# A change to a kernel

A Trainium2 kernel in raw Bass. Each change is traced through the code before it is run; then its result is given, and at the end why.

## The inputs

From the reference program:

~~~python
kernel_name = 'mk_decoder_postln_d1_seqx_r2_0cd444'
~~~

The reference program's inputs, by name, type and shape:

~~~text
x: float32 [8, 512, 512]
ctx_1024: float32 [8, 512, 512]
L0_attn_W: float32 [512, 1536]
L0_xattn_Wq: float32 [512, 1024]
L0_xattn_bq: float32 [1024]
L0_xattn_Wk: float32 [512, 1024]
L0_xattn_bk: float32 [1024]
L0_xattn_Wv: float32 [512, 1024]
L0_xattn_bv: float32 [1024]
L0_xattn_Wo: float32 [1024, 512]
L0_xattn_bo: float32 [512]
L0_ffn_cond: float32 [4, 2048, 256]
L0_ffn_mask: float32 [4, 2048]
L0_ffn_W_shared: float32 [512, 512]
L0_ffn_W_expert: float32 [512, 512]
L0_ffn_W_gate: float32 [512, 7]
L0_ffn_bias: float32 [512]
~~~

## The kernel

This version passes the check below. Parts that the changes do not touch are left out, as marked.

~~~python
from contextlib import ExitStack
import concourse.bass as bass
from concourse import mybir
F32 = mybir.dt.float32
F32R = mybir.dt.float32r
ALU = mybir.AluOpType
ACT = mybir.ActivationFunctionType
AX = mybir.AxisListType
P = 128
HI, LO = 0, 1
EPS = 1e-5
NEG = 9000000000000000.0
TERMS = ((HI, HI), (HI, LO), (LO, HI))
class Scope:
    def __init__(self, nc, ctx, stage):
        self.nc, self.ctx, self.stage = nc, ctx, stage
    def sb(self, name, shape, dt=F32):
        return self.ctx.enter_context(self.nc.sbuf_tensor(f"{self.stage}_{name}", shape, dt))
    def ps(self, name, shape):
        return self.ctx.enter_context(self.nc.psum_tensor(f"{self.stage}_{name}", shape, F32))
    def sem(self, name):
        return self.ctx.enter_context(self.nc.semaphore(f"{self.stage}_{name}"))
def as_f32(ap):
    return ap.bitcast(F32)
def three_pass(nc, out, stationary, moving, depth):
    last = (depth - 1, TERMS[-1])
    for k in range(depth):
        for s, m in TERMS:
            ins = nc.tensor.matmul(out, stationary(s, k), moving(m, k), start=(k == 0 and s == m == HI),
                                   stop=((k, (s, m)) == last))
    return ins
class Norm:
    def __init__(self, sc, T, D, name="norm", credit=0):
        self.T, self.D, self.credit = T, D, credit
# ... lines 35 to 37 left out
        self.summed, self.have_stat, self.step, self.have_var, self.have_std, self.normed, self.passed = (
            sc.sem(f"{name}_{n}") for n in ("summed", "have_stat", "step", "have_var", "have_std", "normed", "passed"))
    def link(self, nc, count, ins):
        count[0] = count[0] + 1
        ins.then_inc(self.step, 1)
# ... lines 43 to 80 left out
class Held:
    def __init__(self, sc, D):
        self.first, self.second, self.third = (sc.sb(f"{n}_buffer", [P, 2, 4, 512], F32R)
                                               for n in ("first", "second", "third"))
        self.wv_loaded, self.c_loaded = sc.sem("wv_loaded"), [sc.sem(f"c_loaded{k}") for k in range(D // P)]
        self.x_loaded = sc.sem("x1T_loaded")
    def begin_x2(self, sc, T, D):
        self.x2, self.bo = sc.sb("x2", [P, 2, T, D]), sc.sb("bo", [P, D])
        self.bo_loaded, self.ws_loaded, self.ws_hi, self.ws_lo = (sc.sem(n) for n in (
            "bo_loaded", "ws_loaded", "ws_hi", "ws_lo"))
        self.y_loaded = [sc.sem(f"y2_loaded{u}") for u in range(2)]
        self.norm2 = Norm(sc, T, D, "norm2")
def add_bo(nc, held, u, c):
    x2, T = held.x2[:, u, :, :], held.norm2.T
# ... lines 95 to 97 left out
def load_ctx(sp, held, cparts, b):
    for k, loaded in enumerate(held.c_loaded):
        n = 2 * held.second.shape[-1]
        sp.dma_start(as_f32(held.second[:, :, k, :]),
                     cparts[b, :, k * n:(k + 1) * n].rearrange("p (a n) -> p a n", a=2)).then_inc(loaded, 16)
def load_half(sp, dst, parts, h, loaded):
    pieces = dst.shape[2]
    for k in range(pieces):
        sp.dma_start(as_f32(dst[:, :, k, :]),
                     parts[h * pieces + k].rearrange("p (a n) -> p a n", a=2)).then_inc(loaded, 16)
def load_weights(nc, wqT, wkT, wv, xT, A, WV, xraw, xp, xT_loaded, x_hi, x_lo, D):
    T, K = D // P, xp.shape[2]
    with ExitStack() as ctx:
        sc = Scope(nc, ctx, "w")
# ... lines 112 to 114 left out
        loaded = [[sc.sem(f"loaded{w}{k}") for k in range(T)] for w in range(2)]
        (v_loaded, hi_done, lo_done, v_hi, v_lo, a_mm, a_hi, a_lo) = (sc.sem(n) for n in (
            "v_loaded", "hi_done", "lo_done", "v_hi", "v_lo", "a_mm", "a_hi", "a_lo"))
        with nc.Block() as block:
            @block.sync
            def _(sp):
                for k in range(T):
                    for w, src in enumerate((wqT, wkT)):
# ... lines 123 to 142 left out
            def _(dve):
                for k in range(T):
                    for w in range(2):
                        dve.wait_ge(hi_done, 2 * k + w + 1)
                        nc.vector.tensor_tensor(part[:, w, LO, k, :], raw[:, w, k, :], as_f32(part[:, w, HI, k, :]),
                                                ALU.subtract).then_inc(lo_done, 1)
                for k in range(K):
                    dve.wait_ge(x_hi, k + 1)
                    nc.vector.tensor_tensor(xp[:, LO, k, :], xraw[:, k, :], as_f32(xp[:, HI, k, :]),
                                            ALU.subtract).then_inc(x_lo, 1)
                for m in range(T):
                    dve.wait_ge(a_hi, m + 1)
                    nc.vector.scalar_tensor_tensor(out=A[:, LO, m, :], in0=pa[:, m, :], scalar=float(D) ** -0.5,
                                                   in1=as_f32(A[:, HI, m, :]), op0=ALU.mult,
                                                   op1=ALU.subtract).then_inc(a_lo, 1)
                for k in range(T):
                    dve.wait_ge(v_hi, k + 1)
                    nc.vector.tensor_tensor(WV[:, LO, k, :], raw[:, 2, k, :], as_f32(WV[:, HI, k, :]),
                                            ALU.subtract).then_inc(v_lo, 1)
            @block.tensor
            def _(pe):
                for k in range(T):
                    pe.wait_ge(lo_done, 2 * k + 2)
                    for m in range(T):
                        for s, r in TERMS:
                            ins = nc.tensor.matmul(pa[:, m, :], part[:, 0, s, k, m * P:(m + 1) * P],
                                                   part[:, 1, r, k, :], start=(k == 0 and s == r == HI),
                                                   stop=(k == T - 1 and (s, r) == TERMS[-1]))
                        if k == T - 1:
                            ins.then_inc(a_mm, 1)
def self_attention(nc, x, xT, ctxT, wpair, held, xraw, xT_loaded, x_hi, x_lo, ident, x1, xparts, cparts, wparts,
                   NB, S, D, QSCALE):
    T, K = S // P, D // P
    with ExitStack() as ctx:
        sc = Scope(nc, ctx, "s")
        A, WV, xp = held.first, held.second, held.third
        qp = sc.sb("qp", [P, 2, K, S], F32R)
        vp = sc.sb("vp", [P, 2, T, D], F32R)
        y = sc.sb("y", [P, T, D])
        x1t = sc.sb("x1t", [P, 2, K, S], F32R)
        strip = sc.sb("strip", [P, (2 * T - 1) * P])
        upper = sc.sb("upper", [P, T, S])
        ms = sc.sb("ms", [P, T, S])
        gone = sc.sb("gone", [P, T, S])
        prob = sc.sb("prob", [P, T, S])
        pt = sc.sb("pt", [P, 2, T, S], F32R)
        negmax, den, rden = sc.sb("negmax", [P, T]), sc.sb("den", [P, T]), sc.sb("rden", [P, T])
        NWP = len(wparts)
        assert K == NWP and D == S
        wraw = sc.sb("wraw", [P, NWP, D])
        wsp = sc.sb("wsp", [P, NWP, 2, D], F32R)
        proj, spsum = sc.ps("proj", [P, 2, 512]), sc.ps("score", [P, 2, 512])
# ... lines 195 to 198 left out
        ones_made, sum_mm, sum_copied, sum_added, lower = (sc.sem(n) for n in (
            "ones_made", "sum_mm", "sum_copied", "sum_added", "lower"))
        passed = sc.sem("passed")
        (x_loaded, q_mm, q_hi, q_lo, s_mm, v_mm, v_hi, v_lo, t_mm, pt_hi, pt_lo, av_mm,
         x1t_mm, x1t_hi, x1t_out, strip_step, cut, is_zero, masked, prob_exp, have_rden, prob_ready, y_stored,
         x1t_stored, base, w_loaded, w_scaled, w_hi, w_lo, w_stored, c_stored) = (sc.sem(n) for n in (
             "x_loaded", "q_mm", "q_hi", "q_lo", "s_mm", "v_mm", "v_hi", "v_lo",
# ... lines 206 to 219 left out
        with nc.Block() as block:
            @block.sync
            def _(sp):
                def load_xT(b):
                    sp.dma_start(xraw[:, :, :], xT[b].rearrange("(k p) n -> p k n", p=P)).then_inc(xT_loaded, 16)
                def store_x1T(b):
                    sp.wait_ge(x1t_out, K * b + K)
                    sp.dma_start(xparts[b], as_f32(x1t[:, :, :, :])).then_inc(x1t_stored, 16)
                def store_last_x1T():
                    b, dst = NB - 1, xparts[NB - 1].rearrange("p (a k n) -> p a k n", a=2, k=K)
                    for k in range(K):
                        sp.wait_ge(x1t_out, K * b + k + 1)
                        sp.dma_start(dst[:, :, k, :], as_f32(x1t[:, :, k, :])).then_inc(x1t_stored, 16)
                def load_ctx_round(b):
                    sp.dma_start(wraw[:, :, :], ctxT[b].rearrange("(k p) n -> p k n", p=P)).then_inc(w_loaded, 16)
                def store_ctx(b, n):
                    sp.wait_ge(w_lo, NWP * (n + 1))
                    sp.dma_start(cparts[b], as_f32(wsp[:, :, :, :])).then_inc(c_stored, 16)
                def body(b, first, last):
# ... lines 239 to 254 left out
                    for w, dst in enumerate(wparts):
                        sp.wait_ge(w_lo, NWP * weights_round(b, first) + w + 1)
                        sp.dma_start(dst[b], as_f32(wsp[:, w, :, :])).then_inc(w_stored, 16)
# ... lines 258 to 271 left out
                sp.dma_start(as_f32(held.third[:, :, :, :]), xparts[0]).then_inc(held.x_loaded, 16)
# ... lines 273 to 277 left out
            def _(pool):
# ... lines 279 to 284 left out
                def split_round(n, free, stored):
                    if free is not None:
                        pool.wait_ge(stored, free)
                    for w in range(NWP):
# ... lines 289 to 292 left out
                        nc.gpsimd.tensor_tensor(wsp[:, w, LO, :], wraw[:, w, :], as_f32(wsp[:, w, HI, :]),
# ... lines 294 to 317 left out
            def _(act):
# ... lines 319 to 323 left out
                def split_x(b):
                    act.wait_ge(xT_loaded, 16 * b + 16)
                    act.wait_ge(s_mm, T * b)
# ... lines 327 to 329 left out
                def body(b, first, last):
# ... lines 331 to 344 left out
                    for kind, i in V_ORDER:
# ... lines 346 to 351 left out
                        elif i == 0 and kind == "s":
                            act.wait_ge(sum_mm, (T - 1) * b + 1)
                            nc.scalar.copy(left_sum[:, :], spsum[:, 0, :]).then_inc(sum_copied, 1)
# ... lines 355 to 365 left out
            def _(dve):
# ... lines 367 to 370 left out
                def split_x(b, ks):
                    for k in ks:
                        dve.wait_ge(x_hi, K * b + k + 1)
                        nc.vector.tensor_tensor(xp[:, LO, k, :], xraw[:, k, :], as_f32(xp[:, HI, k, :]),
                                                ALU.subtract).then_inc(x_lo, 1)
                def q_tile(b, m):
                    dve.wait_ge(q_hi, K * b + m + 1)
                    nc.vector.tensor_tensor(qp[:, LO, m, :], proj[:, m % 2, :], as_f32(qp[:, HI, m, :]),
                                            ALU.subtract).then_inc(q_lo, 1)
                def x1_tile(b, k):
                    dve.wait_ge(x1t_hi, K * b + k + 1)
                    nc.vector.tensor_tensor(x1t[:, LO, k, :], tpsum[:, k % 2, :], as_f32(x1t[:, HI, k, :]),
                                            ALU.subtract).then_inc(x1t_out, 1)
                def cut_tile(b, i, first):
                    dve.wait_ge(s_mm, T * b + i + 1)
# ... lines 386 to 390 left out
                    nc.vector.tensor_tensor(upper[:, i, i * P:], spsum[:, i % 2, i * P:],
                                            strip[:, (T - 1) * P:(2 * T - 1 - i) * P], ALU.mult).then_inc(cut, 1)
                def left_part(b, j):
# ... lines 394 to 397 left out
                    if j:
                        nc.vector.tensor_tensor(left_sum[:, :], spsum[:, j % 2, :], left_sum[:, :],
# ... lines 400 to 408 left out
                def body(b, first, last):
# ... lines 410 to 433 left out
                    for kind, i in V_ORDER_DVE:
                        i = int(i)
                        if kind == "v":
                            dve.wait_ge(v_hi, T * b + i + 1)
                            nc.vector.tensor_tensor(vp[:, LO, i, :], proj[:, i % 2, :], as_f32(vp[:, HI, i, :]),
# ... lines 439 to 443 left out
                        else:
                            n = (i + 1) * P
                            dve.wait_ge(pt_hi, T * b + i + 1)
                            nc.vector.tensor_tensor(pt[:, LO, i, :n], tpsum[:, i % 2, :n], as_f32(pt[:, HI, i, :n]),
# ... lines 448 to 468 left out
            def _(pe):
# ... lines 470 to 490 left out
                def score_tile(b, i, first):
# ... lines 492 to 501 left out
                    three_pass(nc, spsum[:, i % 2, i * P:], queries, lambda h, k: xp[:, h, k, i * P:],
                               K).then_inc(s_mm, 1)
# ... lines 504 to 517 left out
                def value_sum(b, j):
# ... lines 519 to 525 left out
                    for m in (HI, LO):
                        ins = nc.tensor.matmul(spsum[:, j % 2, :], ones[:, :], vp[:, m, j, :], start=(m == HI),
                                               stop=(m == LO))
                    ins.then_inc(sum_mm, 1)
# ... lines 530 to 561 left out
def cross_attention(nc, y_steps, xparts, cparts, wqparts, wkparts, wvparts, woparts, bq, bk, bv, bo, WsT, held, ident,
                    NB, S, D, H, DK):
    T, K = S // P, D // P
    HALVES, HH = 2, H // 2
    GROUPS = HALVES * NB
    PAIRS = HH // 2
    CH = HH * DK
    TILES, AHEAD_S, AHEAD_P = T * HH, 5, 4
    assert 2 * DK == P and CH == 512 and S == 512 and PAIRS == 4 and T == 4 and GROUPS % 2 == 0
    SLOTS = ["V3", "O0", "K2", "Q2", "O1", "O2", "K3", "Q3", "O3", "V0+", "K0+", "Q0+", "V1+", "V2+", "K1+", "Q1+"]
    assert 2 * len(SLOTS) == TILES
    FIRST_AHEAD = SLOTS.index("V0+")
    MADE = [name for name in SLOTS if name[0] != "O"]
    AHEAD = MADE[MADE.index("V0+"):]
    def pieces(name):
        return 1 if name[0] == "V" else 2
    def made(g, name):
        return len(MADE) * g + len(AHEAD) + MADE.index(name) + 1
    def split(g, name, head=1):
        n = MADE.index(name)
        return (sum(map(pieces, MADE)) * g + sum(map(pieces, AHEAD)) + sum(map(pieces, MADE[:n + 1]))
                - (1 - head if name[0] != "V" else 0))
    def pair_slot(g, letter, j):
        return (g - 1, f"{letter}{j}+") if j < 2 else (g, f"{letter}{j}")
    def wait(eng, sem, n):
        if not (isinstance(n, int) and n <= 0):
            eng.wait_ge(sem, n)
    def groups(eng, body):
        body(0, 0, True, False)
        with eng.Fori(0, GROUPS // 2 - 1) as c:
            body(c * 2 + 1, 1, False, False)
            body(c * 2 + 2, 0, False, False)
        body(GROUPS - 1, 1, False, True)
    def ahead(g, t, last):
        return [(g, t)] if t < TILES else [] if last else [(g + 1, t - TILES)]
    def slot(t, first, last):
        name = SLOTS[t // 2]
        return None if (first and name[0] == "O") or (last and name[-1] == "+") else name
    def head_before(g, t, first):
        return [(g, t // T - 1)] if t else [] if first else [(g - 1, HH - 1)]
    with ExitStack() as ctx:
        sc = Scope(nc, ctx, "c")
        WV, cp, xp = held.first, held.second, held.third
        WO = sc.sb("WO", [P, 2, PAIRS, D], F32R)
# ... lines 606 to 611 stand in the diff
        opart, osum = sc.sb("opart", [P, S]), sc.sb("osum", [P, 2, S])
        op = sc.sb("op", [P, 2, PAIRS, S], F32R)
        y = sc.sb("y", [P, T, D])
        negmax, den, rden = sc.sb("negmax", [P, 2, T]), sc.sb("den", [P, 2, T]), sc.sb("rden", [P, 2, T])
        raw_b = [sc.sb("raw_bk", [P, H // 2]), sc.sb("raw_bq", [P, H // 2]), sc.sb("raw_bv", [DK, H])]
        bks, bqs, bvs = (sc.sb("bk", [P, GROUPS * PAIRS]), sc.sb("bq", [P, GROUPS * PAIRS]),
                         sc.sb("bv", [DK, GROUPS * HH]))
        projp, spsum = sc.ps("proj", [P, 2, 512]), sc.ps("score", [P, 2, 512])
        tpsum, opsum = sc.ps("turned", [P, 2, 512]), sc.ps("av", [P, 2, 512])
        (b_loaded, bias_ready, wk_loaded, wq_loaded, wo_loaded, wv_ready, wo_ready, proj_mm,
         proj_hi, proj_lo, s_mm, smax, p_exp, have_rden, p_ready, t_mm, pt_hi, pt_lo, av_mm, o_part, o_sum, op_hi,
         op_lo, wo_mm, wo_out, y_loaded, y_stored, passed) = (sc.sem(n) for n in (
             "b_loaded", "bias_ready", "wk_loaded", "wq_loaded", "wo_loaded", "wv_ready",
             "wo_ready", "proj_mm", "proj_hi", "proj_lo", "s_mm", "smax", "p_exp", "have_rden", "p_ready", "t_mm",
# ... lines 626 to 631 stand in the diff
            own, other = slice(0, DK), slice(DK, P)
            return (own, other) if e == 0 else (other, own)
        with nc.Block() as block:
            @block.sync
            def _(sp):
                def load_x(b):
                    sp.dma_start(as_f32(xp[:, :, :, :]), xparts[b]).then_inc(x_loaded, 16)
                def load_pair(dst, parts, pair, loaded):
                    sp.dma_start(as_f32(dst[:, :, :, :]), parts[pair]).then_inc(loaded, 16)
                def load_y(g):
                    sp.dma_start(y[:, :, :], y_steps[g].rearrange("(t p) d -> p t d", p=P)).then_inc(y_loaded, 16)
                def store_y(g):
                    sp.wait_ge(wo_out, T * g + T)
                    sp.dma_start(y_steps[g + NB].rearrange("(t p) d -> p t d", p=P), y[:, :, :]).then_inc(y_stored, 16)
                    sp.wait_ge(y_stored, 16 * g + 16)
                def load_x2(u):
                    sp.dma_start(held.x2[:, u, :, :], y_steps[2 * NB + u].rearrange(
                        "(t p) d -> p t d", p=P)).then_inc(held.y_loaded[u], 16)
                def double_k(g, name):
                    ring = int(name[1]) % 2
                    for e in range(2):
                        own, other = sides(e)
# ... lines 654 to 659 stand in the diff
                for dst, src in zip(raw_b, (bk, bq, bv)):
                    sp.dma_start(dst[:, :], src).then_inc(b_loaded, 16)
                load_pair(wq, wqparts, 0, wq_loaded)
                load_y(0)
                sp.dma_start(held.bo[:, :], bo.partition_broadcast(P)).then_inc(held.bo_loaded, 16)
                sp.wait_ge(proj_mm, made(-1, "K0+"))
                load_pair(wk, wkparts, 1, wk_loaded)
# ... lines 667 to 677 stand in the diff
                    if closes:
                        sp.wait_ge(proj_mm, made(g, "V3"))
                        if last:
                            load_x2(0)
                            sp.dma_start(held.x2[:, 1, :, :],
                                         WsT.rearrange("(k p) n -> p k n", p=P)).then_inc(held.ws_loaded, 16)
                        else:
                            load_half(sp, WV, wvparts, nh, wv_loaded)
                    for name, following in (("K2", (h, 3)), ("K3", (nh, 0))):
                        final = last and following[1] == 0
                        sp.wait_ge(proj_mm, made(g, name))
                        if not final:
                            load_pair(wk, wkparts, following[0] * PAIRS + following[1], wk_loaded)
                        if name == "K3" and not last:
                            load_ctx(sp, held, cparts, nb)
                        double_k(g, name)
# ... lines 694 to 699 stand in the diff
                        if closes:
                            sp.wait_ge(wv_loaded, 16 * K * (nh + 1))
                        sp.sem_inc(wv_ready, 1)
                    if not (opens and h == 0):
                        store_y(g - 1)
                        load_y(g)
                    if opens:
                        wait(sp, wo_mm, T * g)
                        load_half(sp, WO, woparts, h, wo_loaded)
                    if not last:
                        for name, j in (("K0+", 1), ("K1+", 2)):
                            sp.wait_ge(proj_mm, made(g, name))
                            load_pair(wk, wkparts, nh * PAIRS + j, wk_loaded)
# ... lines 713 to 718 stand in the diff
                for h in range(HALVES):
                    body(NB * h, 0, h, True, False)
                    with sp.Fori(1, NB - 1) as b:
                        body(b + NB * h, b, h, False, False)
                    body(NB * h + NB - 1, NB - 1, h, False, True)
                sp.wait_ge(held.ws_lo, K)
                load_x2(1)
                for i in range(T):
                    sp.wait_ge(wo_out, T * (GROUPS - 1) + i + 1)
                    sp.dma_start(y_steps[GROUPS - 1 + NB, i * P:(i + 1) * P, :], y[:, i, :]).then_inc(y_stored, 16)
                sp.wait_ge(y_stored, 16 * (GROUPS - 1 + T))
            @block.gpsimd
            def _(pool):
                def norm_tile(g, t):
                    n, i = divmod(t, T)
                    pool.wait_ge(have_rden, TILES * g + t + 1)
                    pool.sem_inc(passed, 1)
                    nc.gpsimd.tensor_scalar(prob[:, n % 2, i, :], prob[:, n % 2, i, :], rden[:, n % 2, i:i + 1], 1.0,
                                            ALU.mult, ALU.mult).then_inc(p_ready, 1)
                def split_hi(g, j):
                    pool.wait_ge(o_sum, HH * g + 2 * j + 2)
                    if j == 0:
                        wait(pool, wo_mm, T * g)
                    pool.sem_inc(passed, 1)
                    nc.gpsimd.tensor_scalar(op[:, HI, j, :], osum[:, j % 2, :], 1.0, 1.0, ALU.mult,
                                            ALU.mult).then_inc(op_hi, 1)
                def split_lo(g, j):
                    pool.wait_ge(op_hi, PAIRS * g + j + 1)
                    nc.gpsimd.tensor_tensor(op[:, LO, j, :], osum[:, j % 2, :], as_f32(op[:, HI, j, :]),
                                            ALU.subtract).then_inc(op_lo, 1)
                SPLIT_AT = {18: 0, 20: 1, 25: 2}
                def body(g, u, first, last):
                    for t in range(TILES):
                        if t == 1 and not first:
                            split_hi(g - 1, PAIRS - 1)
                            split_lo(g - 1, PAIRS - 1)
                        for tile in ahead(g, t + AHEAD_P, last):
                            norm_tile(*tile)
# ... lines 757 to 766 left out
                split_hi(GROUPS - 1, PAIRS - 1)
                split_lo(GROUPS - 1, PAIRS - 1)
            @block.scalar
            def _(act):
                def exp_tile(g, t):
                    n, i = divmod(t, T)
                    head = HH * g + n
                    act.wait_ge(smax, T * head + i + 1)
                    if i == 0:
                        wait(act, t_mm, T * head - T)
                    nc.scalar.activation(prob[:, n % 2, i, :], spsum[:, i % 2, :], ACT.Exp,
                                         bias=negmax[:, n % 2, i:i + 1], scale=1.0,
                                         accum_out=den[:, n % 2, i:i + 1]).then_inc(p_exp, 1)
                def proj_hi_part(g, name, u):
# ... lines 781 to 783 left out
                    if name[0] == "V":
                        if j == 0:
                            wait(act, av_mm, TILES * (G - 1))
                        ring = 1 - u if name[-1] == "+" else u
                        nc.scalar.copy(vs[:, ring, j, :, 0:DK],
                                       bank.rearrange("p (h d) -> p h d", d=DK)).then_inc(proj_hi, 1)
                        return
                    bias = bks if name[0] == "K" else bqs
                    wait(act, s_mm, T * (HH * G + 2 * j - 2))
                    for e in range(2):
                        rows = sides(e)[0]
                        dst = ks[rows, j % 2, e, HI, :] if name[0] == "K" else qs[rows, j % 2, e, :]
                        nc.scalar.activation(dst, bank[rows, :], ACT.Identity,
                                             bias=bias[rows, bass.ds(G * PAIRS + j, 1)], scale=1.0).then_inc(proj_hi, 1)
                def pt_tile(g, t):
                    act.wait_ge(t_mm, TILES * g + t + 1)
                    wait(act, av_mm, TILES * g + t - 1)
                    nc.scalar.copy(pt[:, t % 2, HI, :], tpsum[:, t % 2, :]).then_inc(pt_hi, 1)
                def o_first(g, n):
                    head = HH * g + n
                    act.wait_ge(av_mm, T * head + T)
                    wait(act, o_sum, head - 1)
                    nc.scalar.activation(opart[sides(n % 2)[0], :], opsum[0:DK, n % 2, :], ACT.Identity,
                                         bias=bvs[:, bass.ds(head, 1)], scale=1.0).then_inc(o_part, 1)
                def body(g, u, first, last):
                    for t in range(TILES):
                        for tile in ahead(g, t + AHEAD_P, last):
                            exp_tile(*tile)
                        pt_tile(g, t)
                        if t % T == 0:
                            for head in head_before(g, t, first):
                                o_first(*head)
# ... lines 816 to 835 left out
            def _(dve):
                def max_tile(g, t):
                    n, i = divmod(t, T)
                    dve.wait_ge(s_mm, TILES * g + t + 1)
                    nc.vector.tensor_reduce(negmax[:, n % 2, i:i + 1], spsum[:, i % 2, :], AX.X, ALU.max,
                                            negate=True).then_inc(smax, 1)
                def recip(g, t):
                    n, i = divmod(t, T)
                    dve.wait_ge(p_exp, TILES * g + t + 1)
                    nc.vector.reciprocal(rden[:, n % 2, i:i + 1], den[:, n % 2, i:i + 1]).then_inc(have_rden, 1)
                def proj_lo_part(g, name, u, heads=(0, 1)):
                    bank, j = projp[:, SLOTS.index(name) % 2, :], int(name[1])
                    G = g + 1 if name[-1] == "+" else g
                    if name[0] == "V":
                        ring = 1 - u if name[-1] == "+" else u
                        dve.wait_ge(proj_hi, split(g, name))
                        nc.vector.tensor_tensor(vs[:, ring, j, :, DK:], bank.rearrange("p (h d) -> p h d", d=DK),
                                                as_f32(vs[:, ring, j, :, 0:DK]), ALU.subtract).then_inc(proj_lo, 1)
                        return
                    bias = bks if name[0] == "K" else bqs
                    for e in heads:
                        rows, other = sides(e)
                        dve.wait_ge(proj_hi, split(g, name, e))
                        if name[0] == "K":
                            hi, lo = ks[rows, j % 2, e, HI, :], ks[rows, j % 2, e, LO, :]
                        else:
                            hi, lo = qs[rows, j % 2, e, :], qs[other, j % 2, e, :]
                        nc.vector.scalar_tensor_tensor(out=lo, in0=bank[rows, :],
                                                       scalar=bias[rows, bass.ds(G * PAIRS + j, 1)], in1=as_f32(hi),
                                                       op0=ALU.add, op1=ALU.subtract).then_inc(proj_lo, 1)
                def add_out(g, name):
                    i = int(name[1])
                    if i == 0:
                        dve.wait_ge(y_loaded, 16 * g)
                    dve.wait_ge(wo_mm, T * (g - 1) + i + 1)
                    nc.vector.tensor_tensor(y[:, i, :], projp[:, SLOTS.index(name) % 2, :], y[:, i, :],
                                            ALU.add).then_inc(wo_out, 1)
                def pt_tile(g, t):
                    dve.wait_ge(pt_hi, TILES * g + t + 1)
                    nc.vector.tensor_tensor(pt[:, t % 2, LO, :], tpsum[:, t % 2, :], as_f32(pt[:, t % 2, HI, :]),
                                            ALU.subtract).then_inc(pt_lo, 1)
                def o_second(g, n):
                    head = HH * g + n
                    dve.wait_ge(o_part, head + 1)
                    wait(dve, op_lo, PAIRS * g + n // 2 - 1)
                    rows = sides(n % 2)[0]
                    nc.vector.tensor_tensor(osum[rows, n // 2 % 2, :], opsum[DK:P, n % 2, :], opart[rows, :],
                                            ALU.add).then_inc(o_sum, 1)
                def finish_slot(g, u, t, first, last):
                    if t < 2:
                        return proj_lo_part(g - 1, SLOTS[-1], 1 - u, (t,))
                    name = slot(t - 2, first, last)
                    if name and name[0] in "KQ":
                        proj_lo_part(g, name, u, (t % 2,))
                    elif name and t % 2 == 0:
# ... lines 891 to 904 stand in the diff
                            nc.vector.tensor_tensor(held.third[:, LO, k, :], held.x2[:, 1, k, :],
                                                    as_f32(held.third[:, HI, k, :]), ALU.subtract).then_inc(held.ws_lo, 1)
                        pt_tile(g, t)
                dve.wait_ge(b_loaded, 48)
                for raw, dst, scale in zip(raw_b, (bks, bqs, bvs), (1.0, float(NB) ** -0.5, 1.0)):
                    halves = dst[:, :].rearrange("p (h b j) -> p h b j", h=HALVES, b=NB)
                    for b in range(NB):
                        nc.vector.tensor_scalar(halves[:, :, b, :], raw[:, :].rearrange("p (h j) -> p h j", h=HALVES),
                                                scale, None, ALU.mult).then_inc(bias_ready, 1)
                dve.wait_ge(bias_ready, 3 * NB)
                for name in AHEAD:
                    if name != AHEAD[-1]:
                        proj_lo_part(-1, name, 1)
                    if name == "V2+":
                        for t in range(2):
                            max_tile(0, t)
                for t in range(2, AHEAD_S):
                    max_tile(0, t)
                    recip(0, t - 2)
                recip(0, AHEAD_P - 1)
                groups(dve, body)
                o_second(GROUPS - 1, HH - 1)
                x2, norm2 = held.x2[:, 0, :, :], held.norm2
                for i in range(T):
                    norm2.stats(nc, 0, i, x2)
                add_out(GROUPS, "O0")
                norm2.variance(nc, 0)
                add_out(GROUPS, "O1")
                norm2.inverse(nc, 0)
                norm2.scale(nc, x2, x2)
                add_out(GROUPS, "O2")
                add_out(GROUPS, "O3")
            @block.tensor
            def _(pe):
                def bank_free(g, name, first, before=True):
                    s = SLOTS.index(name) - 2
                    if first and s >= 0 and SLOTS[s][0] == "O":
                        s -= 2
                    if s < 0:
                        g, s = g - 1, s + len(SLOTS)
                    if SLOTS[s][0] == "O":
                        pe.wait_ge(wo_out, T * (g - 1) + int(SLOTS[s][1]) + 1)
                    else:
                        pe.wait_ge(proj_lo, split(g, SLOTS[s]))
                def project(g, name, u, part=0, parts=1):
                    G, j = (g + 1 if name[-1] == "+" else g), int(name[1])
                    out = projp[:, SLOTS.index(name) % 2, :]
                    mms = [(k, s, m) for k in range(K) for s, m in TERMS]
                    lo, hi = part * len(mms) // parts, (part + 1) * len(mms) // parts
                    if part == 0:
                        if name == "V0+":
                            pe.wait_ge(wv_ready, G + 1)
                        if name[0] == "K":
                            pe.wait_ge(wk_loaded, 16 * (PAIRS * G + j + 1))
                        if name[0] == "Q":
                            pe.wait_ge(wq_loaded, 16 * (PAIRS * G + j + 1))
                        if name == "Q0+":
                            pe.wait_ge(x_loaded, 16 * G + 16)
                        if name == "O0":
                            pe.wait_ge(wo_ready, g)
                    for n, (k, s, m) in enumerate(mms[lo:hi], lo):
                        if name == "V0+" and n % len(TERMS) == 0:
                            pe.wait_ge(c_loaded[k], 16 * G + 16)
                        if name[0] == "K":
                            l, r = wk[:, s, k, :], cp[:, m, k, :]
                        elif name[0] == "Q":
                            l, r = wq[:, s, k, :], xp[:, m, k, :]
                        elif name[0] == "V":
                            l, r = cp[:, s, k, j * P:(j + 1) * P], WV[:, m, k, :]
                        else:
                            if j == 0 and n % len(TERMS) == 0:
                                pe.wait_ge(op_lo, PAIRS * (g - 1) + k + 1)
                            l, r = op[:, s, k, j * P:(j + 1) * P], WO[:, m, k, :]
# ... lines 978 to 994 stand in the diff
                    wait(pe, pt_lo, T * head + k - 1)
                    for i in range(T):
                        if k == 0:
                            pe.wait_ge(p_ready, T * head + i + 1)
                        ins = nc.tensor.transpose(tpsum[:, k % 2, i * P:(i + 1) * P],
                                                  prob[:, n % 2, i, k * P:(k + 1) * P], ident[:, :])
                    ins.then_inc(t_mm, 1)
                def values(g, t, u):
                    n, k = divmod(t, T)
                    head = HH * g + n
                    if k == 0:
                        wait(pe, o_sum, head - 1)
                    if n == 0:
                        pe.wait_ge(proj_lo, split(g, "V3") if k == T - 1 else split(g - 1, f"V{k}+"))
                    pe.wait_ge(pt_lo, T * head + k + 1)
                    for m in (HI, LO):
                        ins = nc.tensor.matmul(opsum[:, n % 2, :], vs[:, u, k, n, :], pt[:, k % 2, m, :],
                                               start=(k == 0 and m == HI), stop=(k == T - 1 and m == LO))
# ... lines 1013 to 1025 stand in the diff
                        elif not first:
                            values(g - 1, TILES - 1, 1 - u)
                for name in AHEAD:
                    if SLOTS.index(name) >= FIRST_AHEAD + 2:
# ... lines 1030 to 1039 stand in the diff
                    if i >= 2:
                        pe.wait_ge(wo_out, T * (GROUPS - 1) + i - 1)
                    project(GROUPS, f"O{i}", 0)
def feed_forward(nc, y_in, WeT, Wg, bias, held, ident, out, NB, S, D, NG):
    T, K, RING = S // P, D // P, 2
    SHARED, EXPERT = 0, 1
    PAD = 8
    assert NB % RING == 0 and T == 4 and K == 4 and NG < PAD
    with ExitStack() as ctx:
        sc = Scope(nc, ctx, "f")
        x2, raw = held.x2, sc.sb("raw", [P, K, D])
        W = [held.third, sc.sb("We", [P, 2, K, D], F32R)]
        graw, G = sc.sb("graw", [P, K, P]), sc.sb("G", [P, 2, K, P], F32R)
        bias_all = sc.sb("bias", [P, D])
        x2T = sc.sb("x2T", [P, RING, 2, K, S], F32R)
        z = sc.sb("z", [P, RING, T, D])
        logitT = sc.sb("logitT", [P, S])
        e = sc.sb("e", [P, T, PAD])
        gneg, den = sc.sb("gneg", [P, T]), sc.sb("den", [P, T])
        best = sc.sb("best", [P, T, PAD])
        total, route, weight = sc.sb("total", [P, T]), sc.sb("route", [P, 2, T]), sc.sb("weight", [P, T])
        prod = sc.ps("prod", [P, RING, 2, D])
        turned = sc.ps("turned", [P, 2, S])
        gateT, logit = sc.ps("gateT", [P, S]), sc.ps("logit", [P, T, P])
        (we_loaded, g_zero, g_loaded, w_hi, w_lo, b_loaded, xb_made, t_mm, x2_hi, x2_lo, gate_mm, gate_out, lt_mm,
         g_max, e_done, e_pad, w_step, w_done, prod_mm, z_mid) = (sc.sem(n) for n in (
             "we_loaded", "g_zero", "g_loaded", "w_hi", "w_lo", "b_loaded", "xb_made", "t_mm", "x2_hi", "x2_lo", "gate_mm",
             "gate_out", "lt_mm", "g_max", "e_done", "e_pad", "w_step", "w_done", "prod_mm", "z_mid"))
        ranked, passed = sc.sem("ranked"), sc.sem("passed")
        y_loaded, z_stored = held.y_loaded, [sc.sem(f"z_stored{u}") for u in range(RING)]
        WEIGHT_STEPS = 1 + T + 4
        CREDIT = 16
        norm2, norm3 = held.norm2, Norm(sc, T, D, "norm3", credit=CREDIT)
        def done(n):
            return n + CREDIT
        def batches(eng, step):
            if NB > RING:
                with eng.Fori(0, NB // RING - 1) as c:
# ... lines 1078 to 1081 left out
        with nc.Block() as block:
# ... lines 1083 to 1160 left out
            def _(dve):
# ... lines 1162 to 1166 left out
                def turn_lo(b, u):
                    for k in range(K):
                        dve.wait_ge(x2_hi, K * b + k + 1)
                        v.tensor_tensor(x2T[:, u, LO, k, :], turned[:, k % 2, :], as_f32(x2T[:, u, HI, k, :]),
# ... lines 1171 to 1174 left out
                def route_weights(b):
                    count = [WEIGHT_STEPS * b]
                    def link(ins):
                        count[0] = count[0] + 1
                        ins.then_inc(w_step, 1)
# ... lines 1180 to 1206 left out
                v.tensor_tensor(G[:, LO, :, :], graw[:, :, :], as_f32(G[:, HI, :, :]), ALU.subtract).then_inc(w_lo, 1)
                for k in range(K):
                    dve.wait_ge(w_hi, k + 2)
                    v.tensor_tensor(W[EXPERT][:, LO, k, :], raw[:, k, :], as_f32(W[EXPERT][:, HI, k, :]),
# ... lines 1211 to 1235 left out
            def _(pe):
                pe.sem_inc(lt_mm, CREDIT)
                pe.sem_inc(prod_mm, CREDIT)
                def turn(b, u, ks):
                    pe.wait_ge(norm2.normed, T * b + T)
                    for k in ks:
# ... lines 1242 to 1283 left out
def decoder_layer(nc, x, xT, ctxT, wqT, wkT, wv, wpair, bq, bk, bv, bo, WsT, WeT, Wg, bias, out):
    NB, S, D = x.shape
    NPAIR, (DK, H) = wpair.shape[0], bv.shape
    y_steps = nc.dram_tensor("y_steps_scratch", [3 * NB, S, D], F32).ap()
    xparts, cparts = (nc.dram_tensor(f"{n}_scratch", [NB, P, 2 * (D // P) * S], F32).ap() for n in ("x1T", "ctxT"))
    wparts = [nc.dram_tensor(f"{n}_scratch", [NPAIR, P, 2 * D], F32).ap() for n in ("wq", "wk", "wv", "wo")]
    with ExitStack() as ctx:
        sc = Scope(nc, ctx, "all")
        ident = sc.sb("ident", [P, P])
        made = sc.sem("ident_made")
        with nc.Block() as block:
            @block.gpsimd
            def _(pool):
                nc.gpsimd.memset(ident[:, :], 0.0).then_inc(made, 1)
                pool.wait_ge(made, 1)
                nc.gpsimd.affine_select(out=ident[:, :], in_=ident[:, :], compare_op=ALU.not_equal, fill=1.0, base=0,
                                        pattern=[[-1, P]], channel_multiplier=1).then_inc(made, 1)
        held = Held(sc, D)
        with ExitStack() as first_half:
            sx = Scope(nc, first_half, "x")
            xraw = sx.sb("raw", [P, D // P, S])
            xT_loaded, x_hi, x_lo = (sx.sem(n) for n in ("T_loaded", "hi", "lo"))
            load_weights(nc, wqT, wkT, wv, xT, held.first, held.second, xraw, held.third, xT_loaded, x_hi, x_lo, D)
            self_attention(nc, x, xT, ctxT, wpair, held, xraw, xT_loaded, x_hi, x_lo, ident, y_steps, xparts, cparts,
                           wparts, NB, S, D, float(NB) ** -0.5)
        held.begin_x2(sc, S // P, D)
        cross_attention(nc, y_steps, xparts, cparts, *wparts, bq, bk, bv, bo, WsT, held, ident, NB, S, D, H, DK)
        feed_forward(nc, y_steps[2 * NB:3 * NB], WeT, Wg, bias, held, ident, out, NB, S, D, Wg.shape[1])
def kernel(x, ctx_1024, L0_attn_W, L0_xattn_Wq, L0_xattn_bq, L0_xattn_Wk, L0_xattn_bk, L0_xattn_Wv, L0_xattn_bv,
           L0_xattn_Wo, L0_xattn_bo, L0_ffn_cond, L0_ffn_mask, L0_ffn_W_shared, L0_ffn_W_expert, L0_ffn_W_gate,
           L0_ffn_bias):
    import numpy as np
    import concourse.bacc as bacc
    from concourse.bass_utils import run_bass_kernel_spmd
    D, H, DK = x.shape[2], 16, 64
    K, PAIRS = D // P, H * DK // P
    def pair_columns(w):
        return w.reshape(K, P, PAIRS, P).transpose(2, 1, 0, 3).reshape(PAIRS, P, K * P)
    W, Wq, Wk, Wv, Wo = (np.asarray(a) for a in (L0_attn_W, L0_xattn_Wq, L0_xattn_Wk, L0_xattn_Wv, L0_xattn_Wo))
    halves = Wv.reshape(K, P, 2, Wv.shape[1] // 2).transpose(2, 0, 1, 3).reshape(PAIRS, P, Wv.shape[1] // 2)
    arrays = {
        "x": np.asarray(x), "xT": np.asarray(x).transpose(0, 2, 1), "ctxT": np.asarray(ctx_1024).transpose(0, 2, 1),
        "wqT": W[:, :D].T, "wkT": W[:, D:2 * D].T, "wv": W[:, 2 * D:],
        "wpair": np.stack([pair_columns(Wq), pair_columns(Wk), halves, Wo.reshape(PAIRS, P, D)], axis=1),
        "bq": np.asarray(L0_xattn_bq).reshape(PAIRS, P).T, "bk": np.asarray(L0_xattn_bk).reshape(PAIRS, P).T,
        "bv": np.asarray(L0_xattn_bv).reshape(H, DK).T, "bo": np.asarray(L0_xattn_bo).reshape(1, D),
# ... lines 1330 to 1336 stand in the diff
    decoder_layer(nc, *args)
    return run_bass_kernel_spmd(nc, [arrays], core_ids=[0]).results[0]["out"]
~~~

## The check

Each version is built for the chip and then run in the instruction-level simulator with its race detector on. The run must end, and the outputs must be finite and agree with the reference within bounds. A version can fail by a data race, a semaphore race, a deadlock, NaN or inf, wrong values, a read of memory that it has not written, or a refusal by the build. The simulator fills memory that was never written with NaN and refuses most reads of bytes that still belong to an earlier tile. The race detector takes semaphore waits and drains, with what follows from them, as order. Queue order serves between TensorE's matmuls and transposes, except in the row-tile case below; on another engine it does not order a compute instruction's write after an earlier compute instruction's read, whatever the distance. It also counts as data races, when nothing orders them, two engines on one PSUM bank and 32-partition quadrant, reads included; two matmuls from different row tiles of one tiling mode into one bank and quadrant; and two Pool instructions in which different Q7 cores both read or both write the same 16 partitions, the cores being counted from each operand's start partition. A wait on an engine's compute instruction covers its earlier compute instructions. Most reads of SBUF or PSUM bytes last written under another tensor's name are refused, padding included.

## Change 1, to the kernel above

~~~diff
--- before.py
+++ after.py
@@ -606,6 +606,7 @@
         wk, wq = sc.sb("wk", [P, 2, K, P], F32R), sc.sb("wq", [P, 2, K, P], F32R)
         qs = sc.sb("qs", [P, 2, 2, S], F32R)
         ks = sc.sb("ks", [P, 2, 2, 2, S], F32R)
+        qd = sc.sb("qd", [P, 2, 2, S], F32R)
         vs = sc.sb("vs", [P, 2, T, HH, 2 * DK], F32R)
         prob = sc.sb("prob", [P, 2, T, S])
         pt = sc.sb("pt", [P, 2, 2, S], F32R)
@@ -626,6 +627,7 @@
              "pt_hi", "pt_lo", "av_mm", "o_part", "o_sum", "op_hi", "op_lo", "wo_mm", "wo_out", "y_loaded", "y_stored",
              "passed"))
         k_doubled = [sc.sem(f"k_doubled{n}") for n in range(2)]
+        q_doubled = [[sc.sem(f"q_doubled{n}{r}") for r in range(2)] for n in range(2)]
         wv_loaded, c_loaded, x_loaded = held.wv_loaded, held.c_loaded, held.x_loaded
         WS_AT = [TILES - 10 + 2 * k for k in range(K)]
         def sides(e):
@@ -654,6 +656,13 @@
                         sp.wait_ge(proj_lo, split(g, name, e))
                         sp.dma_start(as_f32(ks[other, ring, e, :, :]),
                                      as_f32(ks[own, ring, e, :, :])).then_inc(k_doubled[e], 16)
+                def double_q(g, name):
+                    ring = int(name[1]) % 2
+                    for e in range(2):
+                        own, other = sides(e)
+                        sp.wait_ge(proj_hi, split(g, name, e))
+                        sp.dma_start(as_f32(qd[other, ring, e, :]),
+                                     as_f32(qs[own, ring, e, :])).then_inc(q_doubled[e][ring], 16)
                 sp.wait_ge(wv_loaded, 16 * K)
                 sp.sem_inc(wv_ready, 1)
                 load_pair(wk, wkparts, 0, wk_loaded)
@@ -667,11 +676,13 @@
                 double_k(-1, "K0+")
                 sp.wait_ge(proj_mm, made(-1, "Q0+"))
                 load_pair(wq, wqparts, 1, wq_loaded)
+                double_q(-1, "Q0+")
                 sp.wait_ge(proj_mm, made(-1, "K1+"))
                 load_pair(wk, wkparts, 2, wk_loaded)
                 double_k(-1, "K1+")
                 sp.wait_ge(proj_mm, made(-1, "Q1+"))
                 load_pair(wq, wqparts, 2, wq_loaded)
+                double_q(-1, "Q1+")
                 def body(g, b, h, opens, closes):
                     last = closes and h == HALVES - 1
                     nb, nh = (0, h + 1) if closes else (b + 1, h)
@@ -694,6 +705,7 @@
                         if not final:
                             sp.wait_ge(proj_mm, made(g, "Q" + name[1]))
                             load_pair(wq, wqparts, following[0] * PAIRS + following[1], wq_loaded)
+                        double_q(g, "Q" + name[1])
                         if name == "K3" and not last:
                             load_x(nb)
                     if not last:
@@ -713,6 +725,7 @@
                             double_k(g, name)
                             sp.wait_ge(proj_mm, made(g, "Q" + name[1:]))
                             load_pair(wq, wqparts, nh * PAIRS + j, wq_loaded)
+                            double_q(g, "Q" + name[1:])
                     if opens:
                         sp.wait_ge(wo_loaded, 16 * K * (h + 1))
                     sp.sem_inc(wo_ready, 1)
@@ -891,14 +904,18 @@
                         add_out(g, name) if name[0] == "O" else proj_lo_part(g, name, u)
                 def body(g, u, first, last):
                     for t in range(TILES):
-                        for tile in ahead(g, t + AHEAD_S, last):
-                            max_tile(*tile)
+                        if t % 2 == 0:
+                            for tile in ahead(g, t + AHEAD_S, last):
+                                max_tile(*tile)
                         finish_slot(g, u, t, first, last)
                         if t % T == 1:
                             for head in head_before(g, t - 1, first):
                                 o_second(*head)
                         for tile in ahead(g, t + AHEAD_P, last):
                             recip(*tile)
+                        if t % 2 == 1:
+                            for tile in ahead(g, t + AHEAD_S, last):
+                                max_tile(*tile)
                         if last and t - 1 in WS_AT:
                             k = WS_AT.index(t - 1)
                             dve.wait_ge(held.ws_hi, k + 1)
@@ -978,17 +995,22 @@
                         ins = nc.tensor.matmul(out, l, r, start=(n == 0), stop=(n == len(mms) - 1))
                     if part == parts - 1:
                         ins.then_inc(wo_mm if name[0] == "O" else proj_mm, 1)
-                def scores(g, t):
+                def score_pair(g, t):
                     n, i = divmod(t, T)
                     head, j, e = HH * g + n, n // 2, n % 2
+                    own, other = sides(e)
                     if i == 0:
                         pe.wait_ge(proj_lo, split(*pair_slot(g, "Q", j), e))
                         pe.wait_ge(k_doubled[e], 16 * (PAIRS * g + j + 1))
-                    wait(pe, p_exp, T * head + i - 1)
-                    for m in (HI, LO):
-                        ins = nc.tensor.matmul(spsum[:, i % 2, :], qs[:, j % 2, e, i * P:(i + 1) * P],
-                                               ks[:, j % 2, e, m, :], start=(m == HI), stop=(m == LO))
-                    ins.then_inc(s_mm, 1)
+                    for d in range(2):
+                        wait(pe, p_exp, T * head + i + d - 1)
+                        nc.tensor.matmul(spsum[:, d, :], qs[:, j % 2, e, (i + d) * P:(i + d + 1) * P],
+                                         ks[:, j % 2, e, HI, :], start=True, stop=False)
+                    if i == 0:
+                        pe.wait_ge(q_doubled[e][j % 2], 16 * (PAIRS // 2 * g + j // 2 + 1))
+                    for d, (q, rows) in enumerate(((qs, own), (qd, other))):
+                        nc.tensor.matmul(spsum[:, d, :], q[rows, j % 2, e, (i + d) * P:(i + d + 1) * P],
+                                         ks[rows, j % 2, e, LO, :], start=False, stop=True).then_inc(s_mm, 1)
                 def turn(g, t):
                     n, k = divmod(t, T)
                     head = HH * g + n
@@ -1013,13 +1035,14 @@
                     ins.then_inc(av_mm, 1)
                 def body(g, u, first, last):
                     for t in range(TILES):
-                        for tile in ahead(g, t + AHEAD_S, last):
-                            scores(*tile)
                         name = slot(t, first, last)
                         if name:
                             if t % 2 == 0:
                                 bank_free(g, name, first)
                             project(g, name, u, t % 2, 2)
+                        if t % 2 == 1:
+                            for tile in ahead(g, t + AHEAD_S, last):
+                                score_pair(*tile)
                         turn(g, t)
                         if t:
                             values(g, t - 1, u)
@@ -1030,10 +1053,9 @@
                         bank_free(-1, name, False)
                     project(-1, name, 1)
                     if name == "V2+":
-                        for t in range(2):
-                            scores(0, t)
-                for t in range(2, AHEAD_S):
-                    scores(0, t)
+                        score_pair(0, 0)
+                for t in range(2, AHEAD_S, 2):
+                    score_pair(0, t)
                 groups(pe, body)
                 values(GROUPS - 1, TILES - 1, 1)
                 for i in range(T):
@@ -1330,7 +1352,7 @@
         "WsT": np.asarray(L0_ffn_W_shared).T, "WeT": np.asarray(L0_ffn_W_expert).T,
         "Wg": np.asarray(L0_ffn_W_gate), "bias": np.asarray(L0_ffn_bias).reshape(1, D)}
     arrays = {f"in_{name}": np.ascontiguousarray(a) for name, a in arrays.items()}
-    nc = bacc.Bacc("TRN2", target_bir_lowering=False, num_devices=1)
+    nc = bacc.Bacc("TRN2", target_bir_lowering=False, num_devices=1, dynamic_dma_scratch_size=1024)
     args = [nc.dram_tensor(name, a.shape, mybir.dt.from_np(a.dtype), kind="ExternalInput").ap()
             for name, a in arrays.items()]
     args.append(nc.dram_tensor("out", x.shape, F32, kind="ExternalOutput").ap())
~~~

### Trace

1. Hunks in order.
- Adds SBUF `qd` [P,2,2,S] F32R.
- Adds four semaphores `q_doubled[e][ring]`.
- Adds `double_q` on SP: waits on `proj_hi`, copies `qs[own, ring, e]` to `qd[other, ring, e]`.
- Calls it in the prologue for "Q0+" and "Q1+".
- Calls it in the body for "Q2" and "Q3", outside `if not final`.
- Calls it in the body for "Q0+" and "Q1+".
- DVE body: `max_tile` runs first on even t and after `recip` on odd t.
- `scores` becomes `score_pair`: two HI matmuls into `spsum` banks 0 and 1, then two 64-row LO matmuls.
- PE body: `score_pair` moves to odd t, after `project`.
- PE prologue: pairs (0,0), (0,2), (0,4).
- `dynamic_dma_scratch_size=1024`.

2. Space, KiB per partition, in `cross_attention`. Outer: `ident` 0.5, held buffers 48, `x2` 16, `bo` 2, giving 66.5. Inner: `WO` 16, `wk`+`wq` 8, `qs` 8, `ks` 16, `qd` 8, `vs` 32, `prob` 16, `pt` 8, `opart` 2, `osum` 4, `op` 16, `y` 8, giving 142. The biases need NB and the `norm2` buffers are left out; with NB = 8 the biases are near 1.1. The total is about 210. The Trainium skill, "SBUF — State Buffer", gives 224 active with 16 reserved; a scratch of 1 leaves 223. The printed DMAs are all on SP, so the small scratch carries no printed load.

3. Values. `qs[:, ring, e]` holds Q hi on `own` rows and Q lo on `other` rows; `ks[other]` is a DMA copy of `ks[own]`. The full-row HI matmul gives (Qhi+Qlo)·Khi. The LO matmul for d=0 uses `qs[own]`·`ks[own, LO]` = Qhi·Klo. For d=1 it uses `qd[other]` (Q hi copy) against `ks[other, LO]`. Only lo·lo is dropped, as in `TERMS`. Each bank has one `start=True` over all 128 partitions and one accumulate. Only `qd[other]` is read, and `double_q` writes exactly those rows.

4. Tile coverage on PE. Odd t gives tiles t+5: t=1 gives (g,6), t=25 gives (g,30), t=27, 29, 31 give (g+1,0), (g+1,2), (g+1,4). The prologue gives 0, 2, 4. Every even tile appears once, i is 0 or 2, and `s_mm` rises twice per pair in tile order. In the last group `ahead` returns nothing from t=27.

5. `q_doubled` counts. For (e, ring) the increments come once per pair j with j%2 = ring, two per group. The wait is 16·(2g + j//2 + 1): g=0, j=0 gives 16; j=2 gives 32; g=1, j=0 gives 48. Can the next DMA fill an earlier count? The copy for j+2 waits on `proj_hi`, whose ACT write waits `s_mm >= T*(HH*G+2(j+2)-2)`, which covers all scores of pair j on that ring. PE has therefore passed the earlier wait before the next increment, and the same chain orders the `qd` overwrite after its readers. In the `final` case the `proj_mm` wait for Q3 is skipped, but `proj_hi` itself covers the data.

6. Row tiles. The LO matmuls of one pair use rows 0–63 and 64–127 into different banks. The next pair's HI matmul into bank d waits on `p_exp` for the tile before, which follows `smax` and `s_mm` of that bank's LO matmul. For e changing 0 to 1, bank 0 sees row tile 0 then row tile 64, separated by that chain. Within a pair, the HI matmul (128 rows) and the LO matmul (64 rows) share a bank under queue order; they are of different tiling modes, which the check's rule does not count.

7. Bank reuse against readers. Pair (τ, τ+1) waits `p_exp >= τ-1` and `>= τ`, so exp of τ-2 and τ-1 is complete, and each exp waited on its `smax`. DVE max and ACT exp of one tile are ordered by `smax`. The bank is free when it is rewritten.

8. Cycles in the steady body. At odd t PE issues pair (t+5, t+6) and needs exp(t+4), which ACT issues at the head of its step t. That needs max(t+4): t-1 is even, so DVE issues max(t-1+5) at the head of its step t-1, needing `s_mm` from PE step t-2. ACT reaching step t needs `pt_tile(t-1)`, fed by `turn(t-1)`, which PE issued earlier. `exp_tile` with i=0 at step t (t%4=0) waits `t_mm >= t`, met by turn(t-1). At odd t DVE runs `finish_slot`, `o_second`, recip(t+4), then max(t+5), which needs PE's pair at step t. Does that pair need DVE work placed after? For i=0 (t%4=3, n=(t+5)/4): head 4 at t=11 needs Q2 e=0, slot 3 projected at t=6,7, lo part at t=8. Head 5 at t=15 needs e=1, done at t=9. Head 6 at t=19 needs Q3, finished at t=16. Next head 0 at t=27 needs Q0+, finished at t=24. Head 2 at t=3 needs Q1+ e=0, finished by `finish_slot` at t=0. All lie before the blocking max.

9. ACT's `s_mm` wait before writing K2: 4·(4-2) = 8 + 32g, tiles 0–7. Tile 7 is now issued at PE t=1. K3 needs 16: tiles 14, 15 at t=9, while K3 is projected at t=12, 13. K0+ needs 24 by t=17; K1+ needs 32 by t=25. These are earlier than the projections.

10. SP order. Each `double_q` follows `load_pair(wq)` and blocks until ACT writes both heads. Body: Q2 projected at t=7 and copied near t=8; the next SP item waits for K3 (t=13), whose weights were loaded after K2. `load_ctx` precedes, and `load_x(nb)` follows `double_q` Q3 near t=16; PE needs x at t=22. `wv_ready` is needed at t=18 and is raised after an ACT event at about t=16. The ACT slot lines are left out. `double_q` Q1+ precedes `wo_ready`, needed at PE t=2 of the next group; Q1+ is projected at t=31. DVE consumes its hi parts at t=0 and 1, needing no PE work from t=2.

11. Prologue. PE order: V0+, K0+, Q0+, V1+, V2+, pair(0,0), K1+, Q1+, pair 2, pair 4. Pair(0,0) needs `q_doubled[0][0]`, which SP issues after Q0+ before waiting on K1+. Pair 2 needs `p_exp >= 2`. Pair 4 needs `p_exp >= 4`, so max(3) on DVE: the order max2, recip0, max3, recip1, max4 reaches max3 after `s_mm` 4 from pair 2. ACT's prologue is left out; recip(3) on DVE shows exp 0–3 lie ahead of the body. DVE t=0 takes max5, covered by pair 4. Pair 4 needs Q0 e=1 only, made in DVE's prologue.

12. The new DMA reads `qs[own]` while DVE reads it as `hi`: two SBUF reads. ACT's next overwrite of `qs[own]` waits on `s_mm` covering both heads of the pair, which followed both `q_doubled` waits, so the read is complete.

13. No fault follows from the printed lines. The riskiest new accesses are the 64-row LO matmuls into `spsum` and the reuse of `qd`; `wait(pe, p_exp, T * head + i + d - 1)` and ACT's `s_mm` wait close them. The HI-then-LO tiling switch in one bank remains the residual risk. A pass is forecast.

Verdict before the run: it passes the check (chance of passing: 72 in 100).

### Result

The version passed the check. It also gave the right result on a Trainium2 chip.

## Why change 1 passed

A near version failed with a semaphore race:

~~~text
SemaphoreRace: PE (I-6690) waits for semaphore $214 c_q_doubled1 >= 16, which can be met by SP (I-2220) (incremented it to 16) and also by SP (I-2232) (incremented it to 32): on hardware the wait may pass after either.
~~~

From that version to this one:

~~~diff
--- before.py
+++ after.py
@@ -628,5 +628,5 @@
              "passed"))
         k_doubled = [sc.sem(f"k_doubled{n}") for n in range(2)]
-        q_doubled = [sc.sem(f"q_doubled{n}") for n in range(2)]
+        q_doubled = [[sc.sem(f"q_doubled{n}{r}") for r in range(2)] for n in range(2)]
         wv_loaded, c_loaded, x_loaded = held.wv_loaded, held.c_loaded, held.x_loaded
         WS_AT = [TILES - 10 + 2 * k for k in range(K)]
@@ -663,5 +663,5 @@
                         sp.wait_ge(proj_hi, split(g, name, e))
                         sp.dma_start(as_f32(qd[other, ring, e, :]),
-                                     as_f32(qs[own, ring, e, :])).then_inc(q_doubled[e], 16)
+                                     as_f32(qs[own, ring, e, :])).then_inc(q_doubled[e][ring], 16)
                 sp.wait_ge(wv_loaded, 16 * K)
                 sp.sem_inc(wv_ready, 1)
@@ -1008,5 +1008,5 @@
                                          ks[:, j % 2, e, HI, :], start=True, stop=False)
                     if i == 0:
-                        pe.wait_ge(q_doubled[e], 16 * (PAIRS * g + j + 1))
+                        pe.wait_ge(q_doubled[e][j % 2], 16 * (PAIRS // 2 * g + j // 2 + 1))
                     for d, (q, rows) in enumerate(((qs, own), (qd, other))):
                         nc.tensor.matmul(spsum[:, d, :], q[rows, j % 2, e, (i + d) * P:(i + d + 1) * P],
~~~

The change adds a DMA stream, `double_q`, whose completions TensorE counts with `pe.wait_ge(q_doubled...)`. That count is the fragile place. The Trainium skill, "DMA: Bandwidth & Descriptors", states that two DMAs in flight on one semaphore can fill each other's count, so each in-flight slot needs its own semaphore.

The near version kept one semaphore per head side and waited for `16 * (PAIRS * g + j + 1)`. On `q_doubled[1]`, the copies for "Q0+" and "Q1+", from the first two `double_q` calls on SP, are the increments to 16 and 32 in the message. Inside `double_q` the second copy waits only on `proj_hi` of "Q1+", whose `wait(act, s_mm, ...)` evaluates to 4·(0+2−2) = 0 and is skipped. TensorE projects "Q1+" before `score_pair(0, 4)`, where head 1 waits for 16, so either copy could meet that wait.

With `q_doubled[e][ring]`, the next increment on a semaphore comes from pair j+2. For "Q2" at g=0, ScalarE first waits `s_mm >= 8`, tiles 0 to 7, so TensorE has passed both ring-0 waits before the copy issues. The same wait orders the overwrite of `qd` after its readers.

`k_doubled[e]` keeps one semaphore per side. On SP, `double_k` of the next pair follows `double_q` of this pair, and `double_q` waits only on `proj_hi`; the printed lines do not fully show what orders `k_doubled`, and it passed in both kernels.

The trace in hindsight. The forecast was right. Step 5 decided it: it recounted `q_doubled` (16, 32, 48) and closed the overtaking question through ScalarE's `s_mm` wait, the order the near version lacked. It did not test the single-semaphore form.

Step 10 is false in "Each `double_q` follows `load_pair(wq)`": for Q3 of the last group `if not final` skips that load, as step 5 noted; the argument is unchanged. Its "Q1+ is projected at t=31" names the step where `proj_mm` is raised; the two parts run at t=30 and 31.

Step 2 guessed NB = 8 and omitted the `norm2` buffers. Steps 10 and 11 rested on left-out ScalarE lines. The result settles the space total, those two orderings and the switch from 128-row to 64-row matmuls in one bank, the last also on the chip run.

To carry over. When a change adds a DMA into a two-slot ring and a consumer waits on a running count, check that the copy for the next slot is issued only after the consumer has passed its wait, or after the copies that the wait counts have completed. Where neither holds, giving each slot its own semaphore is one cure, as here.
